# A change to a kernel

A Trainium2 kernel in Tile. Each change is traced through the code before it is run; then its result is given, and at the end why.

## The reference

~~~python
import numpy as np
import jax
import jax.numpy as jnp
def _softmax(x, axis=-1):
    return jax.nn.softmax(x, axis=axis)
def _gelu(x):
    return jax.nn.gelu(x, approximate=True)
def _silu(x):
    return jax.nn.silu(x)
def _sigmoid(x):
    return jax.nn.sigmoid(x)
def _layernorm(x, axis=-1, eps=1e-05):
    m = jnp.mean(x, axis=axis, keepdims=True)
    v = jnp.var(x, axis=axis, keepdims=True)
    return (x - m) / jnp.sqrt(v + eps)
def _scatter_add(tgt, idx, src, axis=0):
    return tgt.at[idx].add(src)
def _segment_sum(src, seg, n):
    return jax.ops.segment_sum(src, seg, n)
kernel_name = 'mk_xattn_ffn_d1_seqx_r4_3297f5'
def setup_inputs(seed: int=0):
    np.random.seed(seed)
    _w = jnp.asarray
    def _rec_inputs():
        import jax
        import jax.numpy as jnp
        _rk = jax.random.key(seed)
        x = 7.22e-05 + 1 * jax.random.normal(jax.random.fold_in(_rk, 1), (32, 256, 256), jnp.float32)
        _lenS = 256 - jax.random.randint(jax.random.fold_in(_rk, 7), (32,), 0, max(1, 256 // 4) + 1, jnp.int32)
        _lenS2 = 77 - jax.random.randint(jax.random.fold_in(_rk, 8), (32,), 0, max(1, 77 // 4) + 1, jnp.int32)
        _ctx_1024P = jax.random.normal(jax.random.fold_in(_rk, 11), (32, 16, 256), jnp.float32)
        _ctx_1024c = jax.random.dirichlet(jax.random.fold_in(_rk, 511), 0.3 * jnp.ones((16,), jnp.float32), (32, 77))
        _ctx_1024t = jnp.einsum('bsk,bkd->bsd', _ctx_1024c, _ctx_1024P)
        _ctx_1024t = _ctx_1024t * jax.lax.rsqrt(jnp.mean(jnp.square(_ctx_1024t)) + 1e-12) * 0.953939
        ctx_1024 = 4.13588e-05 + 0.999923 * (_ctx_1024t + 0.3 * jax.random.normal(jax.random.fold_in(_rk, 611), (32, 77, 256), jnp.float32))
        return (x, ctx_1024)
    x, ctx_1024 = _rec_inputs()
    def _L0_xattn_setup():
        import jax, jax.numpy as jnp
        import numpy as np
        B, T, D, H = (4, 512, 256, 8)
        HD = D // H
        def _heads(t):
            b, t_, _ = t.shape
            return t.reshape(b, t_, H, HD).transpose(0, 2, 1, 3)
        key = jax.random.key(seed)
        ks = jax.random.split(key, 10)
        s = 1.0 / np.sqrt(D)
        return {'x': jax.random.normal(ks[0], (B, T, D), jnp.float32), 'y': jax.random.normal(ks[1], (B, T, D), jnp.float32), 'Wq': jax.random.normal(ks[2], (D, D), jnp.float32) * s, 'bq': jnp.zeros((D,), jnp.float32), 'Wk': jax.random.normal(ks[3], (D, D), jnp.float32) * s, 'bk': jnp.zeros((D,), jnp.float32), 'Wv': jax.random.normal(ks[4], (D, D), jnp.float32) * s, 'bv': jnp.zeros((D,), jnp.float32), 'Wo': jax.random.normal(ks[5], (D, D), jnp.float32) * s, 'bo': jnp.zeros((D,), jnp.float32)}
    _L0_xattn_all = _L0_xattn_setup()
    _L0_xattn_in = {k: v for k, v in _L0_xattn_all.items() if k in ('Wq', 'bq', 'Wk', 'bk', 'Wv', 'bv', 'Wo', 'bo')}
    del _L0_xattn_all
    def _L0_ffn_setup():
        import jax, jax.numpy as jnp
        import numpy as np
        D_IN, D_HID = (256, 1024)
        def _ternary(key, shape):
            return jax.random.randint(key, shape, -1, 2).astype(jnp.float32)
        def _tlin(x, w, s):
            return jnp.einsum('bsi,oi->bso', x, w) * s
        key = jax.random.key(seed)
        ks = jax.random.split(key, 12)
        inv = lambda fan: 1.0 / np.sqrt(fan).astype(np.float32)
        return {'x': jax.random.normal(ks[0], (4, 512, D_IN), dtype=jnp.float32), 'w1_w': _ternary(ks[1], (D_HID, D_IN)), 'w1_s': jax.random.uniform(ks[2], (D_HID,), dtype=jnp.float32) * inv(D_IN), 'w2_w': _ternary(ks[3], (D_HID, D_IN)), 'w2_s': jax.random.uniform(ks[4], (D_HID,), dtype=jnp.float32) * inv(D_IN), 'h1_w': _ternary(ks[5], (D_HID, D_HID)), 'h1_s': jax.random.uniform(ks[6], (D_HID,), dtype=jnp.float32) * inv(D_HID), 'h2_w': _ternary(ks[7], (D_HID, D_HID)), 'h2_s': jax.random.uniform(ks[8], (D_HID,), dtype=jnp.float32) * inv(D_HID), 'w3_w': _ternary(ks[9], (D_IN, D_HID)), 'w3_s': jax.random.uniform(ks[10], (D_IN,), dtype=jnp.float32) * inv(D_HID)}
    _L0_ffn_all = _L0_ffn_setup()
    _L0_ffn_in = {k: v for k, v in _L0_ffn_all.items() if k in ('w1_w', 'w1_s', 'w2_w', 'w2_s', 'h1_w', 'h1_s', 'h2_w', 'h2_s', 'w3_w', 'w3_s')}
    del _L0_ffn_all
    return {'x': x, 'ctx_1024': ctx_1024, 'L0_xattn_Wq': _L0_xattn_in['Wq'], 'L0_xattn_bq': _L0_xattn_in['bq'], 'L0_xattn_Wk': _L0_xattn_in['Wk'], 'L0_xattn_bk': _L0_xattn_in['bk'], 'L0_xattn_Wv': _L0_xattn_in['Wv'], 'L0_xattn_bv': _L0_xattn_in['bv'], 'L0_xattn_Wo': _L0_xattn_in['Wo'], 'L0_xattn_bo': _L0_xattn_in['bo'], 'L0_ffn_w1_w': _L0_ffn_in['w1_w'], 'L0_ffn_w1_s': _L0_ffn_in['w1_s'], 'L0_ffn_w2_w': _L0_ffn_in['w2_w'], 'L0_ffn_w2_s': _L0_ffn_in['w2_s'], 'L0_ffn_h1_w': _L0_ffn_in['h1_w'], 'L0_ffn_h1_s': _L0_ffn_in['h1_s'], 'L0_ffn_h2_w': _L0_ffn_in['h2_w'], 'L0_ffn_h2_s': _L0_ffn_in['h2_s'], 'L0_ffn_w3_w': _L0_ffn_in['w3_w'], 'L0_ffn_w3_s': _L0_ffn_in['w3_s']}
def reference(x, ctx_1024, L0_xattn_Wq, L0_xattn_bq, L0_xattn_Wk, L0_xattn_bk, L0_xattn_Wv, L0_xattn_bv, L0_xattn_Wo, L0_xattn_bo, L0_ffn_w1_w, L0_ffn_w1_s, L0_ffn_w2_w, L0_ffn_w2_s, L0_ffn_h1_w, L0_ffn_h1_s, L0_ffn_h2_w, L0_ffn_h2_s, L0_ffn_w3_w, L0_ffn_w3_s):
    import jax
    import jax.numpy as jnp
    def _L0_xattn_ref(x, y, Wq, bq, Wk, bk, Wv, bv, Wo, bo):
        import jax, jax.numpy as jnp
        import numpy as np
        B, T, D, H = (4, 512, 256, 8)
        HD = D // H
        def _heads(t):
            b, t_, _ = t.shape
            return t.reshape(b, t_, H, HD).transpose(0, 2, 1, 3)
        Tq, Tk = (x.shape[1], y.shape[1])
        q = _heads(x @ Wq.T + bq)
        k = _heads(y @ Wk.T + bk)
        v = _heads(y @ Wv.T + bv)
        scale = 1.0 / np.sqrt(HD)
        logits = jnp.einsum('bhqd,bhkd->bhqk', q, k) * scale
        causal = jnp.triu(jnp.full((Tq, Tk), -jnp.inf, jnp.float32), k=1)
        logits = logits + causal
        attn = jax.nn.softmax(logits, axis=-1)
        ctx = jnp.einsum('bhqk,bhkd->bhqd', attn, v)
        ctx = ctx.transpose(0, 2, 1, 3).reshape(x.shape[0], Tq, D)
        out = ctx @ Wo.T + bo
        return out
    def _L0_ffn_ref(x, w1_w, w1_s, w2_w, w2_s, h1_w, h1_s, h2_w, h2_s, w3_w, w3_s):
        import jax, jax.numpy as jnp
        import numpy as np
        D_IN, D_HID = (256, 1024)
        def _ternary(key, shape):
            return jax.random.randint(key, shape, -1, 2).astype(jnp.float32)
        def _tlin(x, w, s):
            return jnp.einsum('bsi,oi->bso', x, w) * s
        h = jax.nn.silu(_tlin(x, w1_w, w1_s)) * _tlin(x, w2_w, w2_s)
        h = jax.nn.gelu(_tlin(h, h1_w, h1_s), approximate=False)
        h = jax.nn.gelu(_tlin(h, h2_w, h2_s), approximate=False)
        return _tlin(h, w3_w, w3_s)
    x = x + _L0_xattn_ref(_layernorm(x, axis=-1), ctx_1024, L0_xattn_Wq, L0_xattn_bq, L0_xattn_Wk, L0_xattn_bk, L0_xattn_Wv, L0_xattn_bv, L0_xattn_Wo, L0_xattn_bo)
    x = x + _L0_ffn_ref(_layernorm(x, axis=-1), L0_ffn_w1_w, L0_ffn_w1_s, L0_ffn_w2_w, L0_ffn_w2_s, L0_ffn_h1_w, L0_ffn_h1_s, L0_ffn_h2_w, L0_ffn_h2_s, L0_ffn_w3_w, L0_ffn_w3_s)
    return x
_drawn_inputs = setup_inputs
def setup_inputs(seed=0):
    import zlib
    import numpy as np
    out = dict(_drawn_inputs(seed))
    spreads = {'L0_xattn_bq': (0.0, 0.1),
     'L0_xattn_bk': (0.0, 0.1),
     'L0_xattn_bv': (0.0, 0.1),
     'L0_xattn_bo': (0.0, 0.1)}
    factors = {}
    for name, (base, spread) in spreads.items():
        noise = np.random.default_rng([zlib.crc32(name.encode()), seed]).standard_normal(out[name].shape)
        drawn = base * np.exp(spread * noise) if base else spread * noise
        out[name] = jnp.asarray(drawn.astype(out[name].dtype))
    for name, factor in factors.items():
        out[name] = (out[name] * factor).astype(out[name].dtype)
    return out
~~~

## The kernel

This version passes the check below.

~~~python
import numpy as np
from contextlib import ExitStack
import concourse.bass as bass
import concourse.tile as tile
from concourse import mybir
from concourse.masks import make_identity
F32 = mybir.dt.float32
F32R = mybir.dt.float32r
AF = mybir.ActivationFunctionType
ALU = mybir.AluOpType
AX = mybir.AxisListType
PSUM = bass.MemoryType.PSUM
DRAM = bass.MemoryType.DRAM
B, T, D, NKEY, H, HD, DH = 32, 256, 256, 77, 8, 32, 1024
P = 128
KT = B * NKEY
NQ = 7
NG = KT // NQ
HK = H * NKEY
HG = HK // 2
NC = 5
VC = (NG + P - 1) // P
NCHECK = 22
EPS = 1e-5
SCALE = 1.0 / float(np.sqrt(HD))
S1, S2, SH1, SH2, BQ, BK, BV = 0, 8, 16, 24, 32, 34, 36
PAIRS = [(0, 0), (1, 0), (2, 0), (2, 1), (3, 1), (4, 1)]
def value_pieces():
    out = []
    for h in range(H):
        at, end = h * NKEY, (h + 1) * NKEY
        while at < end:
            c = at // P
            n = min(end, (c + 1) * P) - at
            out.append((PAIRS.index((c, h // 4)), at - c * P, n, h, at - h * NKEY))
            at += n
    return out
def f32(ap):
    return ap.bitcast(F32)
def xattn_ffn(tc: tile.TileContext, x, yT, wqT, wkT, wvT, woT, w1T, w2T, h1T, h2T, w3T, vecs, rows, mask, out):
    nc = tc.nc
    whole = ExitStack()
    const = whole.enter_context(tc.tile_pool(name="const", bufs=1))
    dram = whole.enter_context(tc.tile_pool(name="dram", bufs=1, space=DRAM))
    ident = const.tile([P, P], F32, name="ident")
    make_identity(nc, ident)
    vec = const.tile([P, 38], F32, name="vec")
    nc.sync.dma_start(vec, vecs)
    row = const.tile([P, 2, D], F32, name="row")
    nhalf = const.tile([P, 2], F32, name="nhalf")
    nc.gpsimd.memset(nhalf, -0.5)
    ones = const.tile([P, P], F32, name="ones")
    nc.gpsimd.memset(ones, 1.0)
    inexact = const.tile([P, NCHECK], F32, name="inexact")
    nc.gpsimd.memset(inexact, 0.0)
    kd = dram.tile([P, 4, KT], F32, name="kd")
    vd = dram.tile([KT, 2, D], F32, name="vd")
    x1d = dram.tile([B * T, D], F32, name="x1d")
    sources = (("w1", w1T, 2, DH), ("w2", w2T, 2, DH), ("h1", h1T, 8, DH), ("h2", h2T, 8, DH), ("w3", w3T, 8, D))
    def row_stats(pool, src, name):
        st = pool.tile([P, 2, 6], F32, tag="st", name=f"st{name}")
        mv = pool.tile([P, 2, 2], F32, tag="mv", name=f"mv{name}")
        for t in range(2):
            nc.vector.bn_stats(st[:, t], src[:, t])
        for t in range(2):
            nc.vector.bn_aggr(mv[:, t], st[:, t])
        ve = pool.tile([P, 2], F32, tag="ve", name=f"ve{name}")
        nc.vector.tensor_scalar_add(ve, mv[:, :, 1], EPS)
        rs = pool.tile([P, 2], F32, tag="rs", name=f"rs{name}")
        nc.gpsimd.tensor_tensor(rs, ve, nhalf, ALU.pow)
        return mv, rs
    def norm_rows(pool, src, stats, name):
        mv, rs = stats
        xn = pool.tile([P, 2, D], F32, tag="xn", name=f"xn{name}")
        for t in range(2):
            nc.vector.tensor_scalar(xn[:, t], src[:, t], mv[:, t, 0:1], rs[:, t:t + 1], ALU.subtract, ALU.mult)
        return xn
    def fast_path():
        es = ExitStack()
        fast = es.enter_context(tc.tile_pool(name="fast", bufs=1))
        w1p = es.enter_context(tc.tile_pool(name="work1", bufs=1))
        w2p = es.enter_context(tc.tile_pool(name="work2", bufs=2))
        psf = es.enter_context(tc.tile_pool(name="psf", bufs=4, space=PSUM))
        psa = es.enter_context(tc.tile_pool(name="psa", bufs=2, space=PSUM))
        psb = es.enter_context(tc.tile_pool(name="psb", bufs=1, space=PSUM))
        def load_x(b):
            xt = w2p.tile([P, 2, D], F32, tag="x", name=f"x{b}")
            nc.sync.dma_start(xt, x[b * T:(b + 1) * T].rearrange("(t p) d -> p t d", p=P))
            return xt
        S = {b: {} for b in range(B)}
        def load_next_x(b):
            S[b]["x"] = load_x(b)
        msk = fast.tile([P, NKEY], F32, name="msk")
        kb = fast.tile([P, 2, 2, 4, NKEY], F32R, name="kb")
        vb = fast.tile([P, 6, 2, P], F32R, name="vb")
        pbs = [fast.tile([P, NC * P], F32, name=f"pb{i}") for i in range(2)]
        for t in (kb, vb):
            nc.gpsimd.memset(f32(t), 0.0)
        for t in pbs:
            nc.gpsimd.memset(t[:, HK:], 0.0)
        wf = {}
        for name, src, kk, n in sources:
            wf[name] = fast.tile([P, kk, n], F32R, name=name)
        chunks = [(name, src, k, max(1, 1024 // n), n) for name, src, kk, n in sources for k in range(0, kk, max(1, 1024 // n))]
        def load_w(i):
            name, src, k, step, n = chunks[i]
            nc.gpsimd.dma_start(wf[name][:, k:k + step], src[k * P:(k + step) * P].rearrange("(k p) n -> p k n", p=P))
        def load_ws(a, b):
            for i in range(a, b):
                load_w(i)
        def load_kv(b, at=None):
            keys = kd if at is None else krs[at].rearrange("p g s n -> p (g s) n").bitcast(F32)
            for j in range(4):
                r = slice(j * HD, (j + 1) * HD)
                nc.sync.dma_start(f32(kb[r, :, :, j].rearrange("p g s n -> p (g s) n")), keys[r, :, b * NKEY:(b + 1) * NKEY])
        def load_v(b, part=None):
            for (p, r0, n, h, k0) in value_pieces()[slice(None) if part is None else slice(3 * part, 3 * part + 3)]:
                nc.sync.dma_start(f32(vb[r0:r0 + n, p, :, (h % 4) * HD:(h % 4 + 1) * HD]), vd[b * NKEY + k0:b * NKEY + k0 + n, :, h * HD:(h + 1) * HD])
        def transpose_split(xn, name):
            ps = psa.tile([P, 2, T], F32, tag="a", name=f"pt{name}")
            for k in range(2):
                for t in range(2):
                    nc.tensor.transpose(ps[:, k, t * P:(t + 1) * P], xn[:, t, k * P:(k + 1) * P], ident)
            xr = w1p.tile([P, 2, 2, T], F32R, tag=f"xr{name[0]}", name=f"xr{name}")
            nc.scalar.copy(xr[:, 0], ps)
            nc.vector.tensor_sub(xr[:, 1], ps, f32(xr[:, 0]))
            return xr
        def biased_split(ps, col, tag, b):
            r = w1p.tile([P, 2, 2, T], F32R, tag=tag, name=f"{tag}{b}")
            for g in range(2):
                bias = vec[:, col + g:col + g + 1]
                nc.scalar.activation(r[:, 0, g], ps[:, g], AF.Identity, bias=bias)
                nc.vector.scalar_tensor_tensor(r[:, 1, g], ps[:, g], bias, f32(r[:, 0, g]), ALU.add, ALU.subtract)
            return r
        def a_stats(b):
            S[b]["st"] = row_stats(w1p, S[b]["x"], f"a{b}")
        def a_norm(b):
            xt = S[b]["x"]
            S[b]["xn"] = norm_rows(w1p, xt, S[b].pop("st"), f"a{b}")
            nc.gpsimd.tensor_tensor(xt, xt, row[:, 0:1].to_broadcast([P, 2, D]), ALU.add)
        def a_transpose(b):
            S[b]["xr"] = transpose_split(S[b].pop("xn"), f"a{b}")
        def a_query(b):
            xr = S[b].pop("xr")
            pq = psa.tile([P, 2, T], F32, tag="a", name=f"pq{b}")
            for g in range(2):
                n = 0
                for k in range(2):
                    for (a, c) in ((0, 0), (0, 1), (1, 0)):
                        nc.tensor.matmul(pq[:, g], lhsT=ws["wq"][:, a, k, g * P:(g + 1) * P], rhs=xr[:, c, k], start=n == 0, stop=n == 5)
                        n += 1
            S[b]["qr"] = biased_split(pq, BQ, "qr", b)
        def a_logits(b, t):
            qr = S[b]["qr"]
            tt = slice(t * P, (t + 1) * P)
            pl = psb.tile([P, 2, 512], F32, tag="b", name=f"pl{b}_{t}")
            for g in range(2):
                for n, (a, c) in enumerate(((0, 0), (0, 1), (1, 0))):
                    nc.tensor.matmul(pl[:, g, :HG], lhsT=qr[:, a, g, tt], rhs=kb[:, g, c].rearrange("p h n -> p (h n)"),
                                     start=n == 0, stop=n == 2)
            lv = pl[:, :, :HG].rearrange("p g (h n) -> p g h n", n=NKEY)
            s = w2p.tile([P, H, NKEY], F32, tag="s", name=f"s{b}_{t}")
            sv = s.rearrange("p (g h) n -> p g h n", g=2)
            mx = w2p.tile([P, H], F32, tag="mx", name=f"mx{b}_{t}")
            src = lv
            if t == 0:
                for g in range(2):
                    nc.vector.tensor_add(sv[:, g], lv[:, g], msk.unsqueeze(1).to_broadcast([P, 4, NKEY]))
                src = sv
            nc.vector.tensor_reduce(mx.rearrange("p (g h) -> p g h", g=2), src, AX.X, ALU.max)
            for g in range(2):
                nc.vector.tensor_sub(sv[:, g], src[:, g], mx[:, g * 4:(g + 1) * 4].unsqueeze(2).to_broadcast([P, 4, NKEY]))
            S[b][f"s{t}"] = s
        def a_softmax(b, t):
            s = S[b].pop(f"s{t}")
            nc.scalar.activation(s, s, AF.Exp, scale=SCALE)
            sm = w2p.tile([P, H], F32, tag="sm", name=f"sm{b}_{t}")
            nc.vector.tensor_reduce(sm, s, AX.X, ALU.add)
            nc.vector.reciprocal(sm, sm)
            nc.vector.tensor_mul(pbs[t][:, :HK].rearrange("p (h n) -> p h n", n=NKEY), s, sm.unsqueeze(2).to_broadcast([P, H, NKEY]))
        def a_probs(b, t):
            if t == 0:
                S[b]["pr"] = w1p.tile([P, 2, NC, T], F32R, tag="pr", name=f"pr{b}")
            pr = S[b]["pr"]
            tt = slice(t * P, (t + 1) * P)
            pp = psb.tile([P, 8, P], F32, tag="b", name=f"pp{b}_{t}")
            for c in range(NC):
                nc.tensor.transpose(pp[:, c], pbs[t][:, c * P:(c + 1) * P], ident)
            nc.scalar.copy(pr[:, 0, :, tt], pp[:, :NC])
            nc.vector.tensor_sub(pr[:, 1, :, tt], pp[:, :NC], f32(pr[:, 0, :, tt]))
        def a_values(b):
            pr = S[b].pop("pr")
            pc = psa.tile([P, 2, T], F32, tag="a", name=f"pc{b}")
            for g in range(2):
                n = 0
                for p, (c, gg) in enumerate(PAIRS):
                    if gg != g:
                        continue
                    for (a, e) in ((0, 0), (0, 1), (1, 0)):
                        nc.tensor.matmul(pc[:, g], lhsT=vb[:, p, a], rhs=pr[:, e, c], start=n == 0, stop=n == 8)
                        n += 1
            S[b]["cr"] = biased_split(pc, BV, "cr", b)
        def a_output(b):
            cr, xt = S[b].pop("cr"), S[b].pop("x")
            po = psa.tile([P, 2, D], F32, tag="a", name=f"po{b}")
            for t in range(2):
                n = 0
                for g in range(2):
                    for (a, c) in ((0, 0), (0, 1), (1, 0)):
                        nc.tensor.matmul(po[:, t], lhsT=cr[:, a, g, t * P:(t + 1) * P], rhs=ws["wo"][:, c, g], start=n == 0, stop=n == 5)
                        n += 1
            x1 = w2p.tile([P, 2, D], F32, tag="x1", name=f"x1_{b}")
            nc.vector.tensor_add(x1, po, xt)
            nc.sync.dma_start(x1d[b * T:(b + 1) * T].rearrange("(t p) d -> p t d", p=P), x1)
            S[b]["x1"] = x1
            S[b]["st"] = row_stats(w1p, x1, f"f{b}")
        def a_norm2(b):
            S[b]["xn"] = norm_rows(w1p, S[b]["x1"], S[b].pop("st"), f"f{b}")
        def a_transpose2(b):
            S[b]["x2r"] = transpose_split(S[b].pop("xn"), f"f{b}")
        kvs = ExitStack()
        kvw = kvs.enter_context(tc.tile_pool(name="kvw", bufs=1))
        kvy = kvs.enter_context(tc.tile_pool(name="kvy", bufs=2))
        kv = kvs.enter_context(tc.tile_pool(name="kv", bufs=2))
        y012 = w1p.tile([P, 3, 2, NG], F32, tag="pr", name="y012")
        y3 = w1p.tile([P, 2, NG], F32, tag="cr", name="y3")
        y4 = w1p.tile([P, 2, NG], F32, tag="xrf", name="y4")
        y56 = kvw.tile([P, 2, 2, NG], F32, name="y56")
        stage = [y012[:, 0], y012[:, 1], y012[:, 2], y3, y4, y56[:, 0], y56[:, 1]]
        def load_y(q):
            nc.sync.dma_start(stage[q], yT[:, q * NG:(q + 1) * NG].rearrange("(k p) n -> p k n", p=P))
        def split_y(q):
            yr = yrs[q] = kvy.tile([P, 2, 2, NG], F32R, tag="yr", name=f"yr{q}")
            nc.scalar.copy(yr[:, 0], stage[q])
            (nc.vector if q == 0 else nc.gpsimd).tensor_tensor(yr[:, 1], stage[q], f32(yr[:, 0]), ALU.subtract)
        yrs, krs, ws, wss = {}, {}, {}, {}
        load_y(0)
        def load_weight(name):
            src, tag = {"wk": (wkT, "s"), "wv": (wvT, "s"), "wq": (wqT, "x1"), "wo": (woT, "x1")}[name]
            st = wss[name] = w2p.tile([P, 2, D], F32, tag=tag, name=f"st_{name}")
            nc.sync.dma_start(st, src.rearrange("(k p) n -> p k n", p=P))
        def split_weight(name):
            pool, st = fast if name in ("wq", "wo") else kvw, wss.pop(name)
            w = ws[name] = pool.tile([P, 2, 2, D], F32R, name=name)
            nc.scalar.copy(w[:, 0], st)
            nc.vector.tensor_sub(w[:, 1], st, f32(w[:, 0]))
        load_weight("wk")
        load_weight("wv")
        S[0]["x"] = load_x(0)
        load_weight("wq")
        load_y(1)
        nc.sync.dma_start(row, rows.rearrange("p (a d) -> p a d", a=2))
        nc.sync.dma_start(msk, mask)
        S[1]["x"] = load_x(1)
        for q in range(2, NQ):
            load_y(q)
        load_weight("wo")
        split_weight("wk")
        split_y(0)
        split_weight("wv")
        wk, wv = ws["wk"], ws["wv"]
        a_stats(0)
        split_weight("wq")
        def project(q):
            yr = yrs.pop(q)
            if q + 1 < NQ:
                split_y(q + 1)
            if q < 4:
                load_ws(3 * q, 3 * q + 3)
            kr = krs[q] = kv.tile([P, 2, 2, NG], F32R, tag="kr", name=f"kr{q}")
            for g in range(2):
                pk = psf.tile([P, 512], F32, tag="f", name=f"pk{q}_{g}")
                n = 0
                for k in range(2):
                    for (a, b) in ((0, 0), (0, 1), (1, 0)):
                        nc.tensor.matmul(pk[:, :NG], lhsT=wk[:, a, k, g * P:(g + 1) * P], rhs=yr[:, b, k],
                                         start=n == 0, stop=n == 5)
                        n += 1
                bk = vec[:, BK + g:BK + g + 1]
                nc.scalar.activation(kr[:, g, 0], pk[:, :NG], AF.Identity, bias=bk)
                nc.vector.scalar_tensor_tensor(kr[:, g, 1], pk[:, :NG], bk, f32(kr[:, g, 0]), ALU.add, ALU.subtract)
            yield
            nc.sync.dma_start(kd[:, :, q * NG:(q + 1) * NG], f32(kr.rearrange("p g s n -> p (g s) n")))
            vr = kv.tile([P, VC, 2, D], F32R, tag="vr", name=f"vr{q}")
            for i in range(VC):
                n0, n1 = i * P, min((i + 1) * P, NG)
                rows_ = n1 - n0
                pv = psf.tile([P, 512], F32, tag="f", name=f"pv{q}_{i}")
                n = 0
                for k in range(2):
                    for (a, b) in ((0, 0), (0, 1), (1, 0)):
                        nc.tensor.matmul(pv[:rows_, :D], lhsT=yr[:, a, k, n0:n1], rhs=wv[:, b, k], start=n == 0, stop=n == 5)
                        n += 1
                nc.scalar.copy(vr[:rows_, i, 0], pv[:rows_, :D])
                nc.vector.tensor_sub(vr[:rows_, i, 1], pv[:rows_, :D], f32(vr[:rows_, i, 0]))
                if i >= VC - 2:
                    c0, c1 = (0, VC - 1) if i == VC - 2 else (VC - 1, VC)
                    nc.sync.dma_start(vd[q * NG + c0 * P:q * NG + n1].rearrange("(c p) s d -> p c s d", p=min(P, n1 - c0 * P)),
                                      f32(vr[:min(P, n1 - c0 * P), c0:c1]))
            yield
        first = {
            1: [(a_norm, 0), (a_transpose, 0), (load_kv, 0, 0), (a_stats, 1)],
            2: [(a_query, 0)],
            3: [(a_norm, 1), (a_logits, 0, 0), (load_v, 0, 0)],
            4: [(a_logits, 0, 1), (a_transpose, 1)],
            5: [(a_softmax, 0, 0), (a_softmax, 0, 1), (load_v, 0, 1), (load_v, 0, 2)],
            6: [(a_query, 1), (split_weight, None, "wo"), (load_v, 0, 3)],
            7: [(a_probs, 0, 0)],
            8: [(a_probs, 0, 1)],
            9: [(a_values, 0), (load_kv, 1)],
            11: [(a_output, 0), (load_next_x, 2)],
            12: [(a_norm2, 0), (a_logits, 1, 0)],
            13: [(a_transpose2, 0)],
            14: [(a_stats, 2), (load_ws, None, 12, NCHECK)],
        }
        def keys_values():
            for q in range(NQ):
                yield from project(q)
        for _ in run_steps(keys_values(), 0, first, B):
            pass
        kvs.close()
        ffa = es.enter_context(tc.tile_pool(name="ffa", bufs=1))
        ff2 = es.enter_context(tc.tile_pool(name="ff2", bufs=2))
        ffp = es.enter_context(tc.tile_pool(name="ff1", bufs=1))
        def split(h, tag, b, copy=nc.scalar.copy):
            r = (ffa if tag[1] == "A" else ffp).tile([P, 2, 2, T], F32R, tag=tag, name=f"{tag}_{b}")
            copy(r[:, 0], h)
            nc.vector.tensor_sub(r[:, 1], h, f32(r[:, 0]))
            return r
        def group(ps, w, m, acts, ks, nk):
            for k in ks:
                for e in range(2):
                    nc.tensor.matmul(ps, lhsT=w[:, k, m * P:(m + 1) * P], rhs=acts(e, k), start=k == 0 and e == 0, stop=k == nk - 1 and e == 1)
        def hidden(b, name, w, sv, acts):
            outs, ps = [], {}
            def finish(mm):
                h = ff2.tile([P, 2, T], F32, tag="h", name=f"h{name}{b}_{mm}")
                for i in range(2):
                    m = 2 * mm + i
                    nc.scalar.activation(h[:, i], ps[mm][:, i], AF.Gelu, scale=vec[:, sv + m:sv + m + 1])
                outs.append(split(h, f"r{name}{mm}", b))
            for mm in range(2):
                ps[mm] = psf.tile([P, 2, T], F32, tag="f", name=f"p{name}{b}_{mm}")
                group(ps[mm][:, 0], w, 2 * mm, acts, range(6), 8)
            for mm in range(2):
                group(ps[mm][:, 0], w, 2 * mm, acts, range(6, 8), 8)
            yield
            for mm in range(4):
                if mm not in ps:
                    ps[mm] = psf.tile([P, 2, T], F32, tag="f", name=f"p{name}{b}_{mm}")
                    group(ps[mm][:, 0], w, 2 * mm, acts, range(8), 8)
                    yield
                group(ps[mm][:, 1], w, 2 * mm + 1, acts, range(8), 8)
                finish(mm)
                yield
            return outs
        def ffn(b):
            x1, x2r = S[b].pop("x1"), S[b].pop("x2r")
            a1 = []
            for mm in range(4):
                pg = psf.tile([P, 2, T], F32, tag="f", name=f"pg{b}_{mm}")
                pu = psf.tile([P, 2, T], F32, tag="f", name=f"pu{b}_{mm}")
                for i in range(2):
                    group(pg[:, i], wf["w1"], 2 * mm + i, lambda e, k: x2r[:, e, k], range(2), 2)
                for i in range(2):
                    group(pu[:, i], wf["w2"], 2 * mm + i, lambda e, k: x2r[:, e, k], range(2), 2)
                sg = ff2.tile([P, 2, T], F32, tag="sg", name=f"sg{b}_{mm}")
                h = ff2.tile([P, 2, T], F32, tag="h", name=f"h0{b}_{mm}")
                for i in range(2):
                    m = 2 * mm + i
                    nc.scalar.activation(sg[:, i], pg[:, i], AF.Silu, scale=vec[:, S1 + m:S1 + m + 1])
                    nc.vector.scalar_tensor_tensor(h[:, i], pu[:, i], vec[:, S2 + m:S2 + m + 1], sg[:, i], ALU.mult, ALU.mult)
                a1.append(split(h, f"rA{mm}", b, nc.vector.tensor_copy))
                yield
            a2 = yield from hidden(b, "B", wf["h1"], SH1, lambda e, k: a1[k // 2][:, e, k % 2])
            a3 = yield from hidden(b, "A", wf["h2"], SH2, lambda e, k: a2[k // 2][:, e, k % 2])
            ps = [psf.tile([P, D], F32, tag="f", name=f"po3{b}_{t}") for t in range(2)]
            for ks in (range(6), range(6, 8)):
                for t in range(2):
                    for k in ks:
                        for e in range(2):
                            nc.tensor.matmul(ps[t], lhsT=a3[k // 2][:, e, k % 2, t * P:(t + 1) * P], rhs=wf["w3"][:, k],
                                             start=k == 0 and e == 0, stop=k == 7 and e == 1)
            o = ffp.tile([P, 2, D], F32, tag="o", name=f"o{b}")
            for t in range(2):
                nc.vector.tensor_mul(o[:, t], ps[t], row[:, 1])
            nc.gpsimd.tensor_tensor(o, o, x1, ALU.add)
            nc.sync.dma_start(out[b * T:(b + 1) * T].rearrange("(t p) d -> p t d", p=P), o)
            yield
        def load_check(i):
            name, src, k, step, n = chunks[i]
            wt = S["wt"] = ffp.tile([P, step, n], F32, tag="wt", name=f"wt{i}")
            nc.sync.dma_start(wt, src[k * P:(k + step) * P].rearrange("(k p) n -> p k n", p=P))
        def check_weights(i):
            name, src, k, step, n = chunks[i]
            wt = S.pop("wt")
            ne = ffp.tile([P, step, n], mybir.dt.bfloat16, tag="ne", name=f"ne{i}")
            nc.vector.scalar_tensor_tensor(ne, wt, 1.0, f32(wf[name][:, k:k + step]), ALU.mult, ALU.not_equal,
                                           accum_out=inexact[:, i:i + 1])
        hooks = {
            0: [(a_logits, 1, 1), (load_kv, 2)],
            2: [(a_transpose, 2)],
            4: [(a_query, 2), (a_softmax, 1, 0), (a_softmax, 1, 1)],
            8: [(a_probs, 1, 0)],
            10: [(a_probs, 1, 1)],
            11: [(a_values, 1), (load_v, 2)],
            14: [(a_output, 1), (a_norm2, 1), (load_next_x, 3)],
            17: [(a_transpose2, 1), (a_stats, 3)],
            18: [(a_norm, 3), (a_logits, 2, 0)],
        }
        for b in range(B):
            for i, _ in enumerate(run_steps(ffn(b), b, hooks, B)):
                if b == 0 and i == 0:
                    a_norm(2)
                    load_v(1)
                if b < len(chunks) and i in (5, 12):
                    (load_check if i == 5 else check_weights)(b)
        es.close()
    def general_path():
        with tc.tile_pool(name="flag", bufs=1) as fp, tc.tile_pool(name="flagp", bufs=1, space=PSUM) as fps:
            part = fp.tile([P, 1], F32, name="part")
            nc.vector.tensor_reduce(part, inexact, AX.X, ALU.add)
            total = fps.tile([P, 1], F32, name="total")
            nc.tensor.matmul(total[:1], lhsT=part, rhs=ones[:, 0:1], start=True, stop=True)
            count = fp.tile([1, 1], mybir.dt.int32, name="count")
            nc.vector.tensor_copy(count, total[:1])
            found = nc.values_load(count[0:1, 0:1], min_val=0, max_val=2 * DH * (D + DH) + D * DH)
        with tc.If(found > 0):
            es = ExitStack()
            gw = es.enter_context(tc.tile_pool(name="gw", bufs=1))
            ga = es.enter_context(tc.tile_pool(name="ga", bufs=1))
            gs = es.enter_context(tc.tile_pool(name="gs", bufs=2))
            gp = es.enter_context(tc.tile_pool(name="gp", bufs=2, space=PSUM))
            wg = {}
            for name, src, kk, n in sources:
                wg[name] = gw.tile([P, kk, n], F32, name=f"g{name}")
                nc.sync.dma_start(wg[name], src.rearrange("(k p) n -> p k n", p=P))
            with tc.For_i(0, B * T, T) as at:
                x1 = gs.tile([P, 2, D], F32, name="gx1")
                nc.sync.dma_start(x1, x1d[bass.ds(at, T)].rearrange("(t p) d -> p t d", p=P))
                xn = norm_rows(gs, x1, row_stats(gs, x1, "g"), "g")
                ps = gp.tile([P, 2, T], F32, tag="t", name="gt")
                for k in range(2):
                    for t in range(2):
                        nc.tensor.transpose(ps[:, k, t * P:(t + 1) * P], xn[:, t, k * P:(k + 1) * P], ident)
                x2 = ga.tile([P, 2, T], F32, name="gx2")
                nc.vector.tensor_copy(x2, ps)
                def product(w, acts, m, nk, tag):
                    p = gp.tile([P, T], F32, tag=tag, name=f"g{tag}")
                    for k in range(nk):
                        nc.tensor.matmul(p, lhsT=w[:, k, m * P:(m + 1) * P], rhs=acts[:, k], start=k == 0, stop=k == nk - 1)
                    return p
                acts = ga.tile([P, 8, T], F32, name="gh0")
                for m in range(8):
                    pg = product(wg["w1"], x2, m, 2, "g")
                    pu = product(wg["w2"], x2, m, 2, "u")
                    sg = gs.tile([P, T], F32, name="gsg")
                    nc.scalar.activation(sg, pg, AF.Silu, scale=vec[:, S1 + m:S1 + m + 1])
                    nc.vector.scalar_tensor_tensor(acts[:, m], pu, vec[:, S2 + m:S2 + m + 1], sg, ALU.mult, ALU.mult)
                for name, sv in (("h1", SH1), ("h2", SH2)):
                    nxt = ga.tile([P, 8, T], F32, name=f"gh{name}")
                    for m in range(8):
                        p = product(wg[name], acts, m, 8, "g")
                        nc.scalar.activation(nxt[:, m], p, AF.Gelu, scale=vec[:, sv + m:sv + m + 1])
                    acts = nxt
                o = gs.tile([P, 2, D], F32, name="go")
                for t in range(2):
                    p = gp.tile([P, D], F32, tag="u", name="gu")
                    for k in range(8):
                        nc.tensor.matmul(p, lhsT=acts[:, k, t * P:(t + 1) * P], rhs=wg["w3"][:, k], start=k == 0, stop=k == 7)
                    nc.vector.tensor_mul(o[:, t], p, row[:, 1])
                nc.vector.tensor_add(o, o, x1)
                nc.sync.dma_start(out[bass.ds(at, T)].rearrange("(t p) d -> p t d", p=P), o)
            es.close()
    with tc.manual_schedule():
        fast_path()
    general_path()
    whole.close()
def run_steps(units, b, hooks, nb):
    i = 0
    while True:
        for f, d, *args in hooks.get(i, ()):
            if d is None:
                f(*args)
            elif b + d < nb:
                f(b + d, *args)
        try:
            next(units)
        except StopIteration:
            return
        yield
        i += 1
_INS = ["x", "yT", "wqT", "wkT", "wvT", "woT", "w1T", "w2T", "h1T", "h2T", "w3T", "vecs", "rows", "mask"]
def kernel(x, ctx_1024, L0_xattn_Wq, L0_xattn_bq, L0_xattn_Wk, L0_xattn_bk, L0_xattn_Wv, L0_xattn_bv,
           L0_xattn_Wo, L0_xattn_bo, L0_ffn_w1_w, L0_ffn_w1_s, L0_ffn_w2_w, L0_ffn_w2_s, L0_ffn_h1_w,
           L0_ffn_h1_s, L0_ffn_h2_w, L0_ffn_h2_s, L0_ffn_w3_w, L0_ffn_w3_s):
    import concourse.bacc as bacc
    from concourse.bass_utils import run_bass_kernel_spmd
    c = np.ascontiguousarray
    tr = lambda w: c(np.asarray(w).T)
    col = lambda v: np.asarray(v).reshape(-1, P).T
    q, j = np.arange(P)[:, None], np.arange(NKEY)[None, :]
    arrays = {
        "x": c(np.asarray(x).reshape(B * T, D)),
        "yT": tr(np.asarray(ctx_1024).reshape(KT, D)),
        "wqT": tr(L0_xattn_Wq), "wkT": tr(L0_xattn_Wk), "wvT": tr(L0_xattn_Wv), "woT": tr(L0_xattn_Wo),
        "w1T": tr(L0_ffn_w1_w), "w2T": tr(L0_ffn_w2_w), "h1T": tr(L0_ffn_h1_w), "h2T": tr(L0_ffn_h2_w), "w3T": tr(L0_ffn_w3_w),
        "vecs": c(np.concatenate([col(v) for v in (L0_ffn_w1_s, L0_ffn_w2_s, L0_ffn_h1_s, L0_ffn_h2_s,
                                                   L0_xattn_bq, L0_xattn_bk, L0_xattn_bv)], axis=1)),
        "rows": c(np.broadcast_to(np.concatenate([np.asarray(L0_xattn_bo), np.asarray(L0_ffn_w3_s)])[None], (P, 2 * D))),
        "mask": np.where(j <= q, 0.0, -1e38).astype(np.float32),
    }
    nc = bacc.Bacc("TRN2", target_bir_lowering=False, num_devices=1)
    args = [nc.dram_tensor(f"in_{n}", arrays[n].shape, mybir.dt.from_np(arrays[n].dtype), kind="ExternalInput").ap() for n in _INS]
    args.append(nc.dram_tensor("out_0", (B * T, D), F32, kind="ExternalOutput").ap())
    with tile.TileContext(nc) as tc:
        xattn_ffn(tc, *args)
    r = run_bass_kernel_spmd(nc, [{f"in_{n}": arrays[n] for n in _INS}], core_ids=[0])
    return r.results[0]["out_0"].reshape(B, T, D)
~~~

## The check

Each version is built for the chip and then run in the instruction-level simulator with its race detector on. The run must end, and the outputs must be finite and agree with the reference within bounds. A version can fail by a data race, a semaphore race, a deadlock, NaN or inf, wrong values, a read of memory that it has not written, or a refusal by the build. The simulator fills memory that was never written with NaN and refuses most reads of bytes that still belong to an earlier tile. Tile gives a tile its slot at its first write; tiles of one tag take their slots in the order in which the code first writes them, while other ready work may be reordered; a deadlock over slots is found when the kernel is built. The race detector takes semaphore waits and drains, with what follows from them, as order. Queue order serves between TensorE's matmuls and transposes, except in the row-tile case below; on another engine it does not order a compute instruction's write after an earlier compute instruction's read, whatever the distance. It also counts as data races, when nothing orders them, two engines on one PSUM bank and 32-partition quadrant, reads included; two matmuls from different row tiles of one tiling mode into one bank and quadrant; and two Pool instructions in which different Q7 cores both read or both write the same 16 partitions, the cores being counted from each operand's start partition. A wait on an engine's compute instruction covers its earlier compute instructions. Most reads of SBUF or PSUM bytes last written under another tensor's name are refused, padding included.

## Change 1, to the kernel above

~~~diff
--- before.py
+++ after.py
@@ -37,7 +37,7 @@
     return out
 def f32(ap):
     return ap.bitcast(F32)
-def xattn_ffn(tc: tile.TileContext, x, yT, wqT, wkT, wvT, woT, w1T, w2T, h1T, h2T, w3T, vecs, rows, mask, out):
+def xattn_ffn(tc: tile.TileContext, x, xT, yT, wqT, wkT, wvT, woT, w1T, w2T, h1T, h2T, w3T, vecs, rows, mask, out):
     nc = tc.nc
     whole = ExitStack()
     const = whole.enter_context(tc.tile_pool(name="const", bufs=1))
@@ -56,6 +56,7 @@
     kd = dram.tile([P, 4, KT], F32, name="kd")
     vd = dram.tile([KT, 2, D], F32, name="vd")
     x1d = dram.tile([B * T, D], F32, name="x1d")
+    std = dram.tile([B, 2, P, 2], F32, name="std")
     sources = (("w1", w1T, 2, DH), ("w2", w2T, 2, DH), ("h1", h1T, 8, DH), ("h2", h2T, 8, DH), ("w3", w3T, 8, D))
     def row_stats(pool, src, name):
         st = pool.tile([P, 2, 6], F32, tag="st", name=f"st{name}")
@@ -66,14 +67,12 @@
             nc.vector.bn_aggr(mv[:, t], st[:, t])
         ve = pool.tile([P, 2], F32, tag="ve", name=f"ve{name}")
         nc.vector.tensor_scalar_add(ve, mv[:, :, 1], EPS)
-        rs = pool.tile([P, 2], F32, tag="rs", name=f"rs{name}")
-        nc.gpsimd.tensor_tensor(rs, ve, nhalf, ALU.pow)
-        return mv, rs
-    def norm_rows(pool, src, stats, name):
-        mv, rs = stats
+        nc.gpsimd.tensor_tensor(mv[:, :, 1], ve, nhalf, ALU.pow)
+        return mv
+    def norm_rows(pool, src, mv, name):
         xn = pool.tile([P, 2, D], F32, tag="xn", name=f"xn{name}")
         for t in range(2):
-            nc.vector.tensor_scalar(xn[:, t], src[:, t], mv[:, t, 0:1], rs[:, t:t + 1], ALU.subtract, ALU.mult)
+            nc.vector.tensor_scalar(xn[:, t], src[:, t], mv[:, t, 0:1], mv[:, t, 1:2], ALU.subtract, ALU.mult)
         return xn
     def fast_path():
         es = ExitStack()
@@ -91,7 +90,7 @@
         def load_next_x(b):
             S[b]["x"] = load_x(b)
         msk = fast.tile([P, NKEY], F32, name="msk")
-        kb = fast.tile([P, 2, 2, 4, NKEY], F32R, name="kb")
+        kb = fast.tile([P, 2, 2, 2, 2, NKEY], F32R, name="kb")
         vb = fast.tile([P, 6, 2, P], F32R, name="vb")
         pbs = [fast.tile([P, NC * P], F32, name=f"pb{i}") for i in range(2)]
         for t in (kb, vb):
@@ -110,20 +109,18 @@
                 load_w(i)
         def load_kv(b, at=None):
             keys = kd if at is None else krs[at].rearrange("p g s n -> p (g s) n").bitcast(F32)
+            keys = keys[:, :, b * NKEY:(b + 1) * NKEY]
             for j in range(4):
-                r = slice(j * HD, (j + 1) * HD)
-                nc.sync.dma_start(f32(kb[r, :, :, j].rearrange("p g s n -> p (g s) n")), keys[r, :, b * NKEY:(b + 1) * NKEY])
+                r, i = slice(j * HD, (j + 1) * HD), (j ^ 2) * HD
+                nc.sync.dma_start(f32(kb[r, j // 2, :, :, j % 2].rearrange("p g s n -> p (g s) n")), keys[r])
+                nc.sync.dma_start(f32(kb[i:i + HD, j // 2, :, 0, j % 2]), keys[r, 0::2])
         def load_v(b, part=None):
             for (p, r0, n, h, k0) in value_pieces()[slice(None) if part is None else slice(3 * part, 3 * part + 3)]:
                 nc.sync.dma_start(f32(vb[r0:r0 + n, p, :, (h % 4) * HD:(h % 4 + 1) * HD]), vd[b * NKEY + k0:b * NKEY + k0 + n, :, h * HD:(h + 1) * HD])
-        def transpose_split(xn, name):
-            ps = psa.tile([P, 2, T], F32, tag="a", name=f"pt{name}")
-            for k in range(2):
-                for t in range(2):
-                    nc.tensor.transpose(ps[:, k, t * P:(t + 1) * P], xn[:, t, k * P:(k + 1) * P], ident)
-            xr = w1p.tile([P, 2, 2, T], F32R, tag=f"xr{name[0]}", name=f"xr{name}")
-            nc.scalar.copy(xr[:, 0], ps)
-            nc.vector.tensor_sub(xr[:, 1], ps, f32(xr[:, 0]))
+        def split_rows(src, tag, name):
+            xr = w1p.tile([P, 2, 2, T], F32R, tag=tag, name=name)
+            nc.scalar.copy(xr[:, 0], src)
+            nc.vector.tensor_sub(xr[:, 1], src, f32(xr[:, 0]))
             return xr
         def biased_split(ps, col, tag, b):
             r = w1p.tile([P, 2, 2, T], F32R, tag=tag, name=f"{tag}{b}")
@@ -133,13 +130,20 @@
                 nc.vector.scalar_tensor_tensor(r[:, 1, g], ps[:, g], bias, f32(r[:, 0, g]), ALU.add, ALU.subtract)
             return r
         def a_stats(b):
-            S[b]["st"] = row_stats(w1p, S[b]["x"], f"a{b}")
+            st = row_stats(w1p, S[b]["x"], f"a{b}")
+            nc.sync.dma_start(std[b].rearrange("t p w -> p t w"), st)
+            bc = S[b]["bc"] = w1p.tile([P, 2, T], F32, tag="bc", name=f"bc{b}")
+            nc.sync.dma_start(bc.rearrange("p w n -> p (w n)"), std[b].rearrange("t p w -> (t p w)").unsqueeze(0).to_broadcast([P, 2 * T]))
+            xt = S[b]["xt"] = w1p.tile([P, 2, T], F32, tag="xt", name=f"xt{b}")
+            nc.sync.dma_start(xt, xT[:, b * T:(b + 1) * T].rearrange("(k p) n -> p k n", p=P))
         def a_norm(b):
-            xt = S[b]["x"]
-            S[b]["xn"] = norm_rows(w1p, xt, S[b].pop("st"), f"a{b}")
-            nc.gpsimd.tensor_tensor(xt, xt, row[:, 0:1].to_broadcast([P, 2, D]), ALU.add)
-        def a_transpose(b):
-            S[b]["xr"] = transpose_split(S[b].pop("xn"), f"a{b}")
+            xt = S[b]["xt"]
+            bc = S[b].pop("bc").rearrange("p w n -> p (w n)").rearrange("p (n w) -> p w n", w=2)
+            for w, op in enumerate((ALU.subtract, ALU.mult)):
+                nc.vector.tensor_tensor(xt, xt, bc[:, w].unsqueeze(1).to_broadcast([P, 2, T]), op)
+            nc.gpsimd.tensor_tensor(S[b]["x"], S[b]["x"], row[:, 0:1].to_broadcast([P, 2, D]), ALU.add)
+        def a_split(b):
+            S[b]["xr"] = split_rows(S[b].pop("xt"), "xra", f"xra{b}")
         def a_query(b):
             xr = S[b].pop("xr")
             pq = psa.tile([P, 2, T], F32, tag="a", name=f"pq{b}")
@@ -149,28 +153,34 @@
                     for (a, c) in ((0, 0), (0, 1), (1, 0)):
                         nc.tensor.matmul(pq[:, g], lhsT=ws["wq"][:, a, k, g * P:(g + 1) * P], rhs=xr[:, c, k], start=n == 0, stop=n == 5)
                         n += 1
-            S[b]["qr"] = biased_split(pq, BQ, "qr", b)
-        def a_logits(b, t):
+            qr = S[b]["qr"] = w1p.tile([P, 2, 2, T], F32R, tag="qr", name=f"qr{b}")
+            for g in range(2):
+                bias = vec[:, BQ + g:BQ + g + 1]
+                for i in range(2):
+                    r = slice(64 * i, 64 * i + 64)
+                    nc.scalar.activation(qr[r, g, i], pq[r, g], AF.Identity, bias=bias[r])
+                for i in range(2):
+                    r, o = slice(64 * i, 64 * i + 64), slice(64 - 64 * i, 128 - 64 * i)
+                    nc.vector.scalar_tensor_tensor(qr[o, g, i], pq[r, g], bias[r], f32(qr[r, g, i]), ALU.add, ALU.subtract)
+        def a_logits(b, t, g):
             qr = S[b]["qr"]
-            tt = slice(t * P, (t + 1) * P)
-            pl = psb.tile([P, 2, 512], F32, tag="b", name=f"pl{b}_{t}")
-            for g in range(2):
-                for n, (a, c) in enumerate(((0, 0), (0, 1), (1, 0))):
-                    nc.tensor.matmul(pl[:, g, :HG], lhsT=qr[:, a, g, tt], rhs=kb[:, g, c].rearrange("p h n -> p (h n)"),
-                                     start=n == 0, stop=n == 2)
-            lv = pl[:, :, :HG].rearrange("p g (h n) -> p g h n", n=NKEY)
-            s = w2p.tile([P, H, NKEY], F32, tag="s", name=f"s{b}_{t}")
-            sv = s.rearrange("p (g h) n -> p g h n", g=2)
+            if g == 0:
+                S[b][f"s{t}"] = w2p.tile([P, H, NKEY], F32, tag="s", name=f"s{b}_{t}")
+            s = S[b][f"s{t}"]
+            pl = psb.tile([P, 2, 512], F32, tag="b", name=f"pl{b}_{t}{g}")
+            for i in range(2):
+                nc.tensor.matmul(pl[:, i, :HG], lhsT=qr[:, g, i, t * P:(t + 1) * P], rhs=kb[:, i, g].rearrange("p s h n -> p (s h n)"),
+                                 start=True, stop=True)
+            sg = s[:, g * 4:(g + 1) * 4].rearrange("p (i h) n -> p i (h n)", i=2)
+            nc.scalar.copy(sg, pl[:, :, HG // 2:HG])
+            nc.vector.tensor_add(sg, pl[:, :, :HG // 2], sg)
+            if g == 0:
+                return
+            if t == 0:
+                nc.vector.tensor_add(s, s, msk.unsqueeze(1).to_broadcast([P, H, NKEY]))
             mx = w2p.tile([P, H], F32, tag="mx", name=f"mx{b}_{t}")
-            src = lv
-            if t == 0:
-                for g in range(2):
-                    nc.vector.tensor_add(sv[:, g], lv[:, g], msk.unsqueeze(1).to_broadcast([P, 4, NKEY]))
-                src = sv
-            nc.vector.tensor_reduce(mx.rearrange("p (g h) -> p g h", g=2), src, AX.X, ALU.max)
-            for g in range(2):
-                nc.vector.tensor_sub(sv[:, g], src[:, g], mx[:, g * 4:(g + 1) * 4].unsqueeze(2).to_broadcast([P, 4, NKEY]))
-            S[b][f"s{t}"] = s
+            nc.vector.tensor_reduce(mx, s, AX.X, ALU.max)
+            nc.vector.tensor_sub(s, s, mx.unsqueeze(2).to_broadcast([P, H, NKEY]))
         def a_softmax(b, t):
             s = S[b].pop(f"s{t}")
             nc.scalar.activation(s, s, AF.Exp, scale=SCALE)
@@ -217,7 +227,12 @@
         def a_norm2(b):
             S[b]["xn"] = norm_rows(w1p, S[b]["x1"], S[b].pop("st"), f"f{b}")
         def a_transpose2(b):
-            S[b]["x2r"] = transpose_split(S[b].pop("xn"), f"f{b}")
+            xn = S[b].pop("xn")
+            ps = psa.tile([P, 2, T], F32, tag="a", name=f"pt{b}")
+            for k in range(2):
+                for t in range(2):
+                    nc.tensor.transpose(ps[:, k, t * P:(t + 1) * P], xn[:, t, k * P:(k + 1) * P], ident)
+            S[b]["x2r"] = split_rows(ps, "xrf", f"xrf{b}")
         kvs = ExitStack()
         kvw = kvs.enter_context(tc.tile_pool(name="kvw", bufs=1))
         kvy = kvs.enter_context(tc.tile_pool(name="kvy", bufs=2))
@@ -225,8 +240,8 @@
         y012 = w1p.tile([P, 3, 2, NG], F32, tag="pr", name="y012")
         y3 = w1p.tile([P, 2, NG], F32, tag="cr", name="y3")
         y4 = w1p.tile([P, 2, NG], F32, tag="xrf", name="y4")
-        y56 = kvw.tile([P, 2, 2, NG], F32, name="y56")
-        stage = [y012[:, 0], y012[:, 1], y012[:, 2], y3, y4, y56[:, 0], y56[:, 1]]
+        y5 = kvw.tile([P, 2, NG], F32, name="y5")
+        stage = [y012[:, 0], y012[:, 1], y012[:, 2], y3, y4, y5, y3]
         def load_y(q):
             nc.sync.dma_start(stage[q], yT[:, q * NG:(q + 1) * NG].rearrange("(k p) n -> p k n", p=P))
         def split_y(q):
@@ -252,7 +267,7 @@
         nc.sync.dma_start(row, rows.rearrange("p (a d) -> p a d", a=2))
         nc.sync.dma_start(msk, mask)
         S[1]["x"] = load_x(1)
-        for q in range(2, NQ):
+        for q in range(2, NQ - 1):
             load_y(q)
         load_weight("wo")
         split_weight("wk")
@@ -265,6 +280,8 @@
             yr = yrs.pop(q)
             if q + 1 < NQ:
                 split_y(q + 1)
+                if q == 2:
+                    load_y(NQ - 1)
             if q < 4:
                 load_ws(3 * q, 3 * q + 3)
             kr = krs[q] = kv.tile([P, 2, 2, NG], F32R, tag="kr", name=f"kr{q}")
@@ -299,19 +316,20 @@
                                       f32(vr[:min(P, n1 - c0 * P), c0:c1]))
             yield
         first = {
-            1: [(a_norm, 0), (a_transpose, 0), (load_kv, 0, 0), (a_stats, 1)],
-            2: [(a_query, 0)],
-            3: [(a_norm, 1), (a_logits, 0, 0), (load_v, 0, 0)],
-            4: [(a_logits, 0, 1), (a_transpose, 1)],
-            5: [(a_softmax, 0, 0), (a_softmax, 0, 1), (load_v, 0, 1), (load_v, 0, 2)],
-            6: [(a_query, 1), (split_weight, None, "wo"), (load_v, 0, 3)],
-            7: [(a_probs, 0, 0)],
-            8: [(a_probs, 0, 1)],
-            9: [(a_values, 0), (load_kv, 1)],
-            11: [(a_output, 0), (load_next_x, 2)],
-            12: [(a_norm2, 0), (a_logits, 1, 0)],
-            13: [(a_transpose2, 0)],
-            14: [(a_stats, 2), (load_ws, None, 12, NCHECK)],
+            1: [(load_kv, 0, 0), (a_stats, 1)],
+            2: [(a_norm, 0), (a_split, 0)],
+            3: [(a_query, 0), (load_v, 0, 0)],
+            4: [(a_norm, 1), (a_logits, 0, 0, 0)],
+            5: [(a_logits, 0, 0, 1), (load_v, 0, 1), (load_v, 0, 2), (a_split, 1)],
+            6: [(a_logits, 0, 1, 0), (split_weight, None, "wo"), (load_v, 0, 3)],
+            7: [(a_logits, 0, 1, 1), (a_query, 1)],
+            8: [(a_softmax, 0, 0), (a_softmax, 0, 1)],
+            9: [(a_probs, 0, 0), (load_kv, 1)],
+            10: [(a_probs, 0, 1)],
+            11: [(a_values, 0), (load_next_x, 2)],
+            12: [(a_output, 0), (a_logits, 1, 0, 0)],
+            13: [(a_norm2, 0), (a_logits, 1, 0, 1)],
+            14: [(a_transpose2, 0), (a_stats, 2), (load_ws, None, 12, NCHECK)],
         }
         def keys_values():
             for q in range(NQ):
@@ -381,7 +399,7 @@
                         for e in range(2):
                             nc.tensor.matmul(ps[t], lhsT=a3[k // 2][:, e, k % 2, t * P:(t + 1) * P], rhs=wf["w3"][:, k],
                                              start=k == 0 and e == 0, stop=k == 7 and e == 1)
-            o = ffp.tile([P, 2, D], F32, tag="o", name=f"o{b}")
+            o = ff2.tile([P, 2, D], F32, tag="sg", name=f"o{b}")
             for t in range(2):
                 nc.vector.tensor_mul(o[:, t], ps[t], row[:, 1])
             nc.gpsimd.tensor_tensor(o, o, x1, ALU.add)
@@ -398,15 +416,17 @@
             nc.vector.scalar_tensor_tensor(ne, wt, 1.0, f32(wf[name][:, k:k + step]), ALU.mult, ALU.not_equal,
                                            accum_out=inexact[:, i:i + 1])
         hooks = {
-            0: [(a_logits, 1, 1), (load_kv, 2)],
-            2: [(a_transpose, 2)],
+            0: [(a_logits, 1, 1, 0), (load_kv, 2)],
+            1: [(a_logits, 1, 1, 1)],
+            2: [(a_split, 2)],
             4: [(a_query, 2), (a_softmax, 1, 0), (a_softmax, 1, 1)],
             8: [(a_probs, 1, 0)],
             10: [(a_probs, 1, 1)],
             11: [(a_values, 1), (load_v, 2)],
             14: [(a_output, 1), (a_norm2, 1), (load_next_x, 3)],
+            16: [(a_logits, 2, 0, 0)],
             17: [(a_transpose2, 1), (a_stats, 3)],
-            18: [(a_norm, 3), (a_logits, 2, 0)],
+            18: [(a_logits, 2, 0, 1), (a_norm, 3)],
         }
         for b in range(B):
             for i, _ in enumerate(run_steps(ffn(b), b, hooks, B)):
@@ -490,7 +510,7 @@
             return
         yield
         i += 1
-_INS = ["x", "yT", "wqT", "wkT", "wvT", "woT", "w1T", "w2T", "h1T", "h2T", "w3T", "vecs", "rows", "mask"]
+_INS = ["x", "xT", "yT", "wqT", "wkT", "wvT", "woT", "w1T", "w2T", "h1T", "h2T", "w3T", "vecs", "rows", "mask"]
 def kernel(x, ctx_1024, L0_xattn_Wq, L0_xattn_bq, L0_xattn_Wk, L0_xattn_bk, L0_xattn_Wv, L0_xattn_bv,
            L0_xattn_Wo, L0_xattn_bo, L0_ffn_w1_w, L0_ffn_w1_s, L0_ffn_w2_w, L0_ffn_w2_s, L0_ffn_h1_w,
            L0_ffn_h1_s, L0_ffn_h2_w, L0_ffn_h2_s, L0_ffn_w3_w, L0_ffn_w3_s):
@@ -502,6 +522,7 @@
     q, j = np.arange(P)[:, None], np.arange(NKEY)[None, :]
     arrays = {
         "x": c(np.asarray(x).reshape(B * T, D)),
+        "xT": tr(np.asarray(x).reshape(B * T, D)),
         "yT": tr(np.asarray(ctx_1024).reshape(KT, D)),
         "wqT": tr(L0_xattn_Wq), "wkT": tr(L0_xattn_Wk), "wvT": tr(L0_xattn_Wv), "woT": tr(L0_xattn_Wo),
         "w1T": tr(L0_ffn_w1_w), "w2T": tr(L0_ffn_w2_w), "h1T": tr(L0_ffn_h1_w), "h2T": tr(L0_ffn_h2_w), "w3T": tr(L0_ffn_w3_w),
~~~

### Trace

1. The hunks, in order.
 - A new input `xT` and a DRAM tile `std` are added.
 - `row_stats` puts the inverse deviation into `mv[:, :, 1]`; tag `rs` goes.
 - `kb` becomes `[P, 2, 2, 2, 2, NKEY]`, read as (half i, group g, part s, head in half, key). `load_kv` gains a second copy per j.
 - `a_stats` stores the statistics, broadcasts them into `bc` and loads `xt`; both have one slot in `w1p`. `a_norm` works on `xt`, and `a_split` replaces the first transpose.
 - `a_query` writes `qr` as (g, i) with a 64-partition shift. `a_logits` is cut into one call per g.
 - `y56` becomes `y5`, and stage 6 reuses `y3`. `o` moves to tag `sg`. The tables `first` and `hooks` are rearranged.

2. Statistics. Does `nc.gpsimd.tensor_tensor(mv[:, :, 1], ve, nhalf, ALU.pow)` destroy the variance before it is read? `ve` reads it first, and the pow needs `ve`. All operands are SBUF, so GpSimd may take them. `norm_rows` then reads columns 0:1 and 1:2, both written.

3. Broadcast. `std[b]` is (t p w), 512 floats, copied flat into `bc` (2·256 = 512 floats). The view `"p (n w) -> p w n"` gives n = t·128+p, the token order of `xT`'s columns. w=0 is the mean and w=1 the inverse deviation, matching subtract then mult. The `bc` load follows the `std` store through the same named DRAM tile, so the dependency is tracked. The values are right.

4. `load_kv` layout. For j=0: rows 0:32 of `kb[., 0, :, :, 0]` get high and low parts, and rows 64:96 of `kb[., 0, :, 0, 0]` get the high part, because j^2 = 2. For j=3: rows 96:128 at i=1, h=1, and the copy at rows 32:64. The low slot s=1 on opposite rows is never loaded and keeps the memset zero. `0::2` of (g s) selects s=0 for both g, shape [32, 2, 77] on both sides.

5. `a_query`. For i=0, ACT writes `qr[0:64, g, 0]` with the high part; DVE reads `pq[0:64]`, `bias[0:64]` and `qr[0:64]`, and writes rows 64:128. The SBUF inputs start in one quadrant, there is one PSUM tensor, and the output rows are disjoint from the input rows. Column half s=0 of the product is qhi·khi + qlo·khi, and s=1 is qhi·klo. That equals the old three terms.

6. `a_logits` shapes. rhs has 2·2·77 = 308 = `HG` columns, inside one bank. `sg` is [P, 2, 154], and head g·4+2i+h agrees with j = 2i+h. ACT copies the second half to `sg`, then DVE adds the first half; only one operand is in PSUM. Both sum into the same s, and both g halves are written before `mx` reads it. This closes for a single batch whose `kb` stays put.

7. Does `kb` stay put between the two g calls? It is one tile, allocated in `fast` (bufs=1), and each `load_kv` writes both g.
 - Batch 0: `a_logits` calls sit at steps 4, 5, 6, 7; `(load_kv, 1)` at 9. Safe.
 - Batch 1, t=0: steps 12 and 13 read batch 1's keys. Safe.
 - Batch 1, t=1: the table has `0: [(a_logits, 1, 1, 0), (load_kv, 2)]` and then `1: [(a_logits, 1, 1, 1)]`. For ffn(0), step 0 computes group 0 and then overwrites all of `kb` with batch 2. Step 1 computes group 1 with `rhs=kb[:, i, g]`, g=1, now batch 2's keys.
 The removed arrangement had `(a_logits, 1, 1)` do both groups before `(load_kv, 2)`.

8. Could ordering rescue it? Tile tracks dependencies in the order written: the DMA into `kb` is a write after g=0's reads, and g=1's matmuls are reads after that write. They therefore wait for batch 2's data, which is a properly ordered wrong read and not a race. Middle trip, b=15: logits of batch 16, t=1, heads 4–7 use batch 17's keys. Last trips: b=29 loads batch 31 before finishing batch 30; b=30 has b+2=32, so no load, and batch 31 is right. Batches 1 to 30 are wrong in rows 128–255, heads 4–7. The values remain batch's own (`load_v` is at 11, after `a_values`), so probabilities from unrelated keys weight them: finite and far off.

9. Slot order. `(a_stats, 1)` at step 1 first writes `bc` and `xt` of batch 1, while `a_norm(0)`, `a_split(0)` at step 2 still read batch 0's, with bufs=1. Is that a cycle? The blocked instruction is on the sync queue. Behind it come `kd`/`vd` stores of q=0, which neither `a_norm(0)` nor `a_split(0)` needs; their inputs were loaded earlier on that queue. DVE reaches them through pv work needing only PE and ACT, so the wait resolves. `(load_next_x, 2)` at 11 before `(a_output, 0)` at 12 is alike: `a_output(0)` needs `cr`, `wo`, PSUM, and nothing queued behind that load. A builder that places all engines in one strict order would refuse both; the printed lines do not show what `manual_schedule` does, so this stays a residual risk.

10. Staging. `load_y(6)` into `y3` follows `split_y(3)`, at q=2; `split_y(6)` comes at q=5 (step 10), and `cr` takes the slot at 11. Ordered.

11. Space in the FFN phase, bytes per partition: const 3360; fast 114816; w1p 32896; w2p 13248; rA 16384, rB 16384, wt and ne 6144, sg and h 8192. The total is 211424, against the roughly 208 KiB the Trainium skill gives as usable, so about 1400 remain. The key phase is 45824 against the FFN's 47104, so smaller. It fits.

12. Weighing. The stale-key fault of step 7 happens on every schedule and alters half the heads for half the rows of thirty batches. The slot waits of step 9 are resolvable per engine and are only a doubt about the builder. The forecast is that the build and run complete without race or NaN and the comparison fails.

Verdict before the run: it gives wrong values (chance of passing: 3 in 100).

### Result

The version gave wrong values.

~~~text
output 0 (32, 256, 256): relative error 1.037e-01 (under 2e-2 is asked for); farthest at (15, 240, 134): -0.17327897250652313 for -1.843541145324707
~~~

## Trying a fix

Step 7 found it. The message's farthest element, (15, 240, 134), lies in batch 15, row 240: in rows 128–255 of a batch between 1 and 30; value -0.173 for -1.844. Repair: `(load_kv, 2)` after `(a_logits, 1, 1, 1)`. No other printed `load_kv` entry splits a pair.

~~~diff
--- before.py
+++ after.py
@@ -417,6 +417,6 @@
                                            accum_out=inexact[:, i:i + 1])
         hooks = {
-            0: [(a_logits, 1, 1, 0), (load_kv, 2)],
-            1: [(a_logits, 1, 1, 1)],
+            0: [(a_logits, 1, 1, 0)],
+            1: [(a_logits, 1, 1, 1), (load_kv, 2)],
             2: [(a_split, 2)],
             4: [(a_query, 2), (a_softmax, 1, 0), (a_softmax, 1, 1)],
~~~

Both group calls of rows 128–255 now read their own batch's `kb` before the next load overwrites it, and that load still precedes `(a_logits, 2, 0, 0)` at step 16. No tile or byte is added, and the failing run already built and ended without a race. The remaining risk is a smaller value error hidden by this one; the head layout and the statistics recount correctly, so a pass is likely. Chance of passing: 95 in 100.

The patched version passed the check.

The run confirms that batch 2's load after `(a_logits, 1, 1, 1)` gives values within bounds, and that no second fault stops this version; it was not run on a chip. The patch cures the fault by correcting the written order, and adds no wait beyond what the two reads need. It gives up only one step of lead for the `kb` load, which still comes 15 steps before `(a_logits, 2, 0, 0)`. No other place needs mending.

## Why change 1 failed

A read gets the value of the last write traced before it. Tile keeps that order for `kb` as the code writes it, so a reload placed between two reads is followed faithfully. Before the change, one `a_logits` call read both groups, and `(load_kv, 2)` stood behind it. A chip would compute the same wrong logits (not run), since the read of the next batch's keys is properly ordered.

The trace in hindsight. The forecast was right. Step 7 decided it by placing both group calls against `(load_kv, 2)`, and step 8 showed why dependency tracking cannot help. Step 9 left open what `manual_schedule` does with the early slot writes, which rested on builder code not printed. The patched version keeps those slot orders and the space total of step 11, and it passed, so neither stops the build.

To carry over. When a routine that reads a single-buffered tile is split into several calls spread over a step table, check in each table that every reload of the tile is written after the last of those calls that needs the old contents, and before the first that needs the new ones. Dependency tracking keeps the written order, even where that order is wrong.
